# Adaptive layer-norm block: initial load of the conditioning columns, order of the split modulation sums on PE, and the output tail of the last token tile

A Trainium2 kernel in raw Bass, reviewed for correctness before it was run.

## The reference

~~~python
import numpy as np
import jax
import jax.numpy as jnp
def _softmax(x, axis=-1):
    return jax.nn.softmax(x, axis=axis)
def _gelu(x):
    return jax.nn.gelu(x, approximate=True)
def _silu(x):
    return jax.nn.silu(x)
def _sigmoid(x):
    return jax.nn.sigmoid(x)
def _layernorm(x, axis=-1, eps=1e-05):
    m = jnp.mean(x, axis=axis, keepdims=True)
    v = jnp.var(x, axis=axis, keepdims=True)
    return (x - m) / jnp.sqrt(v + eps)
def _scatter_add(tgt, idx, src, axis=0):
    return tgt.at[idx].add(src)
def _segment_sum(src, seg, n):
    return jax.ops.segment_sum(src, seg, n)
kernel_name = 'mk_adaln_d1_jaxref_r4_f33fa8'
def setup_inputs(seed: int=0):
    np.random.seed(seed)
    _w = jnp.asarray
    def _L0_attn_setup():
        import jax, jax.numpy as jnp
        import numpy as np
        B, T, C, H = (4, 1024, 512, 16)
        Dh = C // H
        def _feature_map(x):
            return jax.nn.elu(x) + 1.0
        key = jax.random.key(seed)
        ks = jax.random.split(key, 7)
        s = 0.02
        return {'x': jax.random.normal(ks[0], (B, T, C), dtype=jnp.float32), 'cos': jax.random.uniform(ks[1], (T, Dh), dtype=jnp.float32), 'sin': jax.random.uniform(ks[2], (T, Dh), dtype=jnp.float32), 'Wq': jax.random.normal(ks[3], (C, C), dtype=jnp.float32) * s, 'Wk': jax.random.normal(ks[4], (C, C), dtype=jnp.float32) * s, 'Wv': jax.random.normal(ks[5], (C, C), dtype=jnp.float32) * s, 'Wo': jax.random.normal(ks[6], (C, C), dtype=jnp.float32) * s}
    _L0_attn_in = _L0_attn_setup()
    def _L0_ffn_setup():
        import jax, jax.numpy as jnp
        import numpy as np
        IN_F, OUT_F = (512, 512)
        N_EXPERTS, RANK, TOP_K = (8, 128, 2)
        key = jax.random.key(seed)
        k_x, k_r, k_a, k_b = jax.random.split(key, 4)
        hidden_states = jax.random.normal(k_x, (4, 1024, IN_F), dtype=jnp.float32)
        router_w = jax.random.normal(k_r, (IN_F, N_EXPERTS), dtype=jnp.float32) * IN_F ** (-0.5)
        Wa = jax.random.normal(k_a, (N_EXPERTS, IN_F, RANK), dtype=jnp.float32) * IN_F ** (-0.5)
        Wb = jax.random.normal(k_b, (N_EXPERTS, RANK, OUT_F), dtype=jnp.float32) * RANK ** (-0.5)
        return {'hidden_states': hidden_states, 'router_w': router_w, 'Wa': Wa, 'Wb': Wb}
    _L0_ffn_in = _L0_ffn_setup()
    _L0_c = _w((lambda *s: np.random.randn(*s).astype(np.float32) * 0.05)(2, 512))
    _L0_wmod = _w((lambda *s: np.random.randn(*s).astype(np.float32) * 0.05)(512, 6 * 512) * 512 ** (-0.5))
    _d = {'L0_attn_x': _L0_attn_in['x'], 'L0_attn_cos': _L0_attn_in['cos'], 'L0_attn_sin': _L0_attn_in['sin'], 'L0_attn_Wq': _L0_attn_in['Wq'], 'L0_attn_Wk': _L0_attn_in['Wk'], 'L0_attn_Wv': _L0_attn_in['Wv'], 'L0_attn_Wo': _L0_attn_in['Wo'], 'L0_ffn_router_w': _L0_ffn_in['router_w'], 'L0_ffn_Wa': _L0_ffn_in['Wa'], 'L0_ffn_Wb': _L0_ffn_in['Wb'], 'L0_c': _L0_c, 'L0_wmod': _L0_wmod}
    _x0 = _d['L0_attn_x']
    _d['L0_attn_x'] = jax.random.normal(jax.random.fold_in(jax.random.key(seed), 1), (2, 1024, 512), dtype=_x0.dtype)
    del _x0
    return _d
def reference(L0_attn_x, L0_attn_cos, L0_attn_sin, L0_attn_Wq, L0_attn_Wk, L0_attn_Wv, L0_attn_Wo, L0_ffn_router_w, L0_ffn_Wa, L0_ffn_Wb, L0_c, L0_wmod):
    def _L0_attn_ref(x, cos, sin, Wq, Wk, Wv, Wo):
        import jax, jax.numpy as jnp
        import numpy as np
        B, T, C, H = (4, 1024, 512, 16)
        Dh = C // H
        def _feature_map(x):
            return jax.nn.elu(x) + 1.0
        b, t, c = x.shape
        h, dh = (H, c // H)
        def proj(W):
            y = jnp.einsum('btc,oc->bto', x, W)
            return y.reshape(b, t, h, dh).transpose(0, 2, 1, 3)
        q = _feature_map(proj(Wq))
        k = _feature_map(proj(Wk))
        v = proj(Wv)
        kv = jnp.einsum('bhtd,bhte->bhde', k, v)
        z = 1.0 / (jnp.einsum('bhtd,bhd->bht', q, k.sum(axis=2)) + 1e-06)
        out = jnp.einsum('bhtd,bhde,bht->bhte', q, kv, z)
        out = out.transpose(0, 2, 1, 3).reshape(b, t, c)
        return jnp.einsum('btc,oc->bto', out, Wo)
    def _L0_ffn_ref(hidden_states, router_w, Wa, Wb):
        import jax, jax.numpy as jnp
        import numpy as np
        IN_F, OUT_F = (512, 512)
        N_EXPERTS, RANK, TOP_K = (8, 128, 2)
        B, S, D = hidden_states.shape
        x = hidden_states.reshape(-1, D)
        norm = jnp.maximum(jnp.linalg.norm(x, axis=-1, keepdims=True), 1e-12)
        router_logits = x / norm @ router_w
        routing_weights = jax.nn.softmax(router_logits.astype(jnp.float32), axis=-1)
        rw, selected_experts = jax.lax.top_k(routing_weights, TOP_K)
        rw = rw / jnp.sum(rw, axis=-1, keepdims=True)
        rw = rw.astype(hidden_states.dtype)
        combine = jnp.sum(jax.nn.one_hot(selected_experts, N_EXPERTS, dtype=rw.dtype) * rw[..., None], axis=1)
        out = jnp.zeros((x.shape[0], OUT_F), dtype=hidden_states.dtype)
        for e in range(N_EXPERTS):
            out = out + combine[:, e, None] * (x @ Wa[e] @ Wb[e])
        return out.reshape(B, S, OUT_F)
    x = L0_attn_x
    mod = (_silu(L0_c) @ L0_wmod).reshape(L0_c.shape[0], 6, 1, -1)
    sa, ca, ga, sb, cb, gb = (mod[:, 0], mod[:, 1], mod[:, 2], mod[:, 3], mod[:, 4], mod[:, 5])
    ga = (2 * (ga >= 0) - 1) * jnp.maximum(jnp.abs(ga), 0.25)
    gb = (2 * (gb >= 0) - 1) * jnp.maximum(jnp.abs(gb), 0.25)
    h = _layernorm(x, axis=-1) * (1 + ca) + sa
    x = x + ga * _L0_attn_ref(h, L0_attn_cos, L0_attn_sin, L0_attn_Wq, L0_attn_Wk, L0_attn_Wv, L0_attn_Wo)
    h = _layernorm(x, axis=-1) * (1 + cb) + sb
    x = x + gb * _L0_ffn_ref(h, L0_ffn_router_w, L0_ffn_Wa, L0_ffn_Wb)
    return x
_drawn_inputs = setup_inputs
def setup_inputs(seed=0):
    import zlib
    import numpy as np
    out = dict(_drawn_inputs(seed))
    spreads = {}
    factors = {'L0_attn_Wq': 8.0, 'L0_attn_Wk': 8.0, 'L0_attn_Wv': 6.904, 'L0_attn_Wo': 7.57}
    for name, (base, spread) in spreads.items():
        noise = np.random.default_rng([zlib.crc32(name.encode()), seed]).standard_normal(out[name].shape)
        drawn = base * np.exp(spread * noise) if base else spread * noise
        out[name] = jnp.asarray(drawn.astype(out[name].dtype))
    for name, factor in factors.items():
        out[name] = (out[name] * factor).astype(out[name].dtype)
    return out
~~~

## The kernel before

This version passed the check below.

Parts that the change does not touch are left out, as marked.

~~~python
from contextlib import ExitStack
import concourse.bass as bass
from concourse import mybir
ALU = mybir.AluOpType
ACT = mybir.ActivationFunctionType
AX = mybir.AxisListType
F32 = mybir.dt.float32
F32R = mybir.dt.float32r
U32 = mybir.dt.uint32
P = 128
LN_EPS = 1e-5
DEN_EPS = 1e-6
NORM_FLOOR = 1e-12
GATE_FLOOR = 0.25
KB = 1024
CA, SA, SB, CB, GA, GB = range(6)
IN_WMOD = [1, 0, 3, 4, 2, 5]
Q, K, V = range(3)
def adaln_block(nc, x, c_cols, wq, wk, wv, wo, router, wa, wb, wmod, out):
    TOK, C = x.shape
    B = c_cols.shape[2]
    E, R, _ = wb.shape
    KC = C // P
    NT = TOK // P
    TB = NT // B
    DH = 32
    H = C // DH
    NB = E * R // C
    EPB = E // NB
# ... lines 30 to 34 left out
    BASE = 16512
    ROW = C * 4
    WQKV_AT = BASE
    WO_AT = WQKV_AT + 2 * 3 * KC * ROW
    XQ_AT = WO_AT + KC * ROW
    U_AT = XQ_AT + NT * ROW
    WA_AT = U_AT + 2 * B * KC * ROW
    MODS_AT = WA_AT + 2 * KC * NB * ROW
    STAGE_AT = MODS_AT + 6 * B * ROW
    SMALL_AT = STAGE_AT + 13 * ROW
# ... lines 45 to 115 left out
    logit_lo = small("logit_lo", [P, E])
    logits = small("logits", [P, E])
    top = small("top", [P, 8])
    top_at = small("top_at", [P, 8], U32)
    top_at_f = small("top_at_f", [P, 2])
    gap = small("gap", [P, 1])
    ratio = small("ratio", [P, 1])
    ratio_1 = small("ratio_1", [P, 1])
    weight = small("weight", [P, 2])
    combine_0 = small("combine_0", [P, E])
    combine_1 = small("combine_1", [P, E])
    combine = small("combine", [P, E])
    with ExitStack() as ctx:
        banks = [ctx.enter_context(nc.psum_tensor(f"bank{n}", [P, C], F32)) for n in range(8)]
        k_ps, v_ps, q_ps, hT_ps, kv_ps, ksum_ps = banks[:6]
        mod_ps = banks[6:8]
        direct_ps = {CA: ksum_ps, SA: kv_ps}
        m_ps = [banks[6:8] + [q_ps, kv_ps], banks[6:8] + [k_ps, v_ps]]
        up_ps = banks[0:2]
        attn_ps, t_ps, ffn_ps, logit_ps = banks[2:6]
        sT_ps = banks[6:8]
        def sem(name):
            return ctx.enter_context(nc.semaphore(name))
        c_in, wo_in, router_in, wa_in, wb_in = (sem(s) for s in ("c_in", "wo_in", "router_in", "wa_in", "wb_in"))
        ca_in, sa_in = ([sem(f"{row}_in{g}") for g in range(2)] for row in ("ca", "sa"))
        sb_in, wmod_in = sem("sb_in"), sem("wmod_in")
        w_in = {j: sem(f"w_in{j}") for j in (Q, K, V)}
        x_in = [sem(f"x_in{n}") for n in range(4)]
        x_again = sem("x_again")
        out_done = sem("out_done")
        const_step, const_ready, ident_ready = sem("const_step"), sem("const_ready"), sem("ident_ready")
        c_exp, silu_step, silu_ready, silu_wide_ready = (sem(s) for s in ("c_exp", "silu_step", "silu_ready", "silu_wide_ready"))
        mod_step, mod_acc_ready, mod_mm, mod_ready = (sem(s) for s in ("mod_step", "mod_acc_ready", "mod_mm", "mod_ready"))
        mod_begun, mod_hi_ready, mod_lo_ready = sem("mod_begun"), sem("mod_hi_ready"), sem("mod_lo_ready")
        gate_step, gates_ready, wo_gated = sem("gate_step"), sem("gates_ready"), sem("wo_gated")
        w_hi_ready, w_lo_ready = sem("w_hi_ready"), sem("w_lo_ready")
        router_hi_ready, router_ready = sem("router_hi_ready"), sem("router_ready")
        wa_hi_ready, wa_ready = sem("wa_hi_ready"), sem("wa_ready")
        wb_hi_ready, wb_ready = sem("wb_hi_ready"), sem("wb_ready")
        bn_ready, stats_ready, var_ready, rstd_ready = (sem(s) for s in ("bn_ready", "stats_ready", "var_ready", "rstd_ready"))
        scaled_ready, h_ready = sem("scaled_ready"), sem("h_ready")
        h_transposed, hT_hi_ready, hT_lo_ready = (sem(s) for s in ("h_transposed", "hT_hi_ready", "hT_lo_ready"))
        k_mm, v_mm, q_mm, kv_mm = (sem(s) for s in ("k_mm", "v_mm", "q_mm", "kv_mm"))
# ... lines 159 to 171 left out
        sp_passed, pool_passed, dve_passed, act_passed, pe_passed = (
            sem(s) for s in ("sp_passed", "pool_passed", "dve_passed", "act_passed", "pe_passed"))
        def wait(eng, s, value):
            if not (isinstance(value, int) and value <= 0):
                eng.wait_ge(s, value)
        def wait_apart(eng, passed, s, value):
            wait(eng, s, value)
            if not isinstance(value, int):
                eng.sem_inc(passed, 1)
        def cols(j, width=P):
            return slice(j * width, (j + 1) * width)
        def f32(t):
            return t.bitcast(F32)
        LOGITS = 2 * P
        CONSTANTS = 7 + P // DH + E
        TOP2 = 10
        block = ctx.enter_context(nc.Block())
        @block.sync
        def _(sp):
            def load_wmod(n):
                j = IN_WMOD[n]
                return sp.dma_start(wmod_raw[:, n, :, :], chunked(wmod[:, cols(j, C)]))
            def load_wo(b):
                return sp.dma_start(wo_f[:], chunked(wo)).then_inc(wo_in, 16)
            sp.dma_start(c_sb[:], c_cols).then_inc(c_in, 16)
            for n, arrived in ((CA, ca_in), (SA, sa_in)):
                for g in range(2):
                    k = slice(g * KC // 2, (g + 1) * KC // 2)
                    sp.dma_start(wmod_raw[:, n, k, :], chunked(wmod[:, cols(IN_WMOD[n], C)])[:, k, :]).then_inc(arrived[g], 16)
            sp.dma_start(xq[:, 0, :], x_t[:, 0, :]).then_inc(x_in[0], 16)
            for j, w in ((K, wk), (V, wv), (Q, wq)):
                sp.dma_start(raw[:, j, :, :], chunked(w)).then_inc(w_in[j], 16)
                if j == V:
                    sp.dma_start(xq[:, 1, :], x_t[:, 1, :]).then_inc(x_in[1], 16)
            load_wmod(SB).then_inc(sb_in, 16)
            sp.dma_start(xq[:, 2:TB, :], x_t[:, 2:TB, :]).then_inc(x_in[2], 16)
            for n in (CB, GA, GB):
                load_wmod(n).then_inc(wmod_in, 16)
            load_wo(0)
            sp.dma_start(router_raw[:], router).then_inc(router_in, 16)
            sp.dma_start(wa_raw[:], chunked(wa)).then_inc(wa_in, 16)
            sp.dma_start(xq[:, TB:NT, :], x_t[:, TB:NT, :]).then_inc(x_in[3], 16)
            sp.wait_ge(m_mm, KC)
            load_wo(1)
            def reload_x(n):
                sp.wait_ge(qz_ready, n + 1)
                sp.dma_start(xq[:, n, :], x_t[:, n, :]).then_inc(x_again, 16)
                wait_apart(sp, sp_passed, x_again, 16 * (n + 1))
            def store(n):
                sp.wait_ge(out_ready, n + 1)
                sp.dma_start(out_t[:, n, :], xq[:, n, :]).then_inc(out_done, 16)
            reload_x(0)
            sp.wait_ge(q_mm, NT)
            sp.dma_start(wb_raw[:], wb.rearrange("e r c -> r e c")).then_inc(wb_in, 16)
            LAG = 4
            with sp.Fori(1, LAG) as n:
                reload_x(n)
            with sp.Fori(LAG, NT) as n:
                reload_x(n)
                store(n - LAG)
            with sp.Fori(NT - LAG, NT - 1) as n:
                store(n)
            sp.wait_ge(last_out_ready, 1)
            sp.dma_start(out_t[:, NT - 1, :], xq[:, NT - 1, :]).then_inc(out_done, 16)
            sp.wait_ge(out_done, 16 * NT)
        @block.gpsimd
        def _(pool):
            nc.gpsimd.memset(ident[:], 1.0).then_inc(const_step, 1)
            pool.wait_ge(const_step, 1)
            nc.gpsimd.affine_select(out=ident[:], in_=ident[:], compare_op=ALU.is_equal, fill=0.0, base=0,
                                    pattern=[[-1, P]], channel_multiplier=1).then_inc(ident_ready, 1)
            pool.wait_ge(ident_ready, 1)
            pool.wait_ge(const_ready, CONSTANTS)
            def inverse_std(m):
                pool.wait_ge(stats_ready, m + 1)
                wait_apart(pool, pool_passed, h_ready, m)
                nc.gpsimd.tensor_scalar(var_eps[:], mean_var[:, 1:2], LN_EPS, None, ALU.add).then_inc(var_ready, 1)
                pool.wait_ge(var_ready, m + 1)
                nc.gpsimd.tensor_tensor(rstd[:], var_eps[:], minus_half[:], ALU.pow).then_inc(rstd_ready, 1)
            inverse_std(0)
            def add_k(i, first):
                pool.wait_ge(k_ready, i + 1)
                if first:
                    wait(pool, ksum_mm, i // TB)
                    nc.gpsimd.tensor_copy(k_acc[:], k_sb[:]).then_inc(k_added, 1)
                else:
                    pool.wait_ge(k_added, i)
                    nc.gpsimd.tensor_tensor(k_acc[:], k_acc[:], k_sb[:], ALU.add).then_inc(k_added, 1)
            def split_wa(t):
                here = cols(t, C) if isinstance(t, int) else bass.ts(t, C)
# ... lines 262 to 265 left out
            def gate_wo(b):
                pool.wait_ge(wo_in, 16 * (b + 1))
                pool.wait_ge(gates_ready, 2)
                nc.gpsimd.tensor_tensor(wo_f[:], wo_f[:], mods[:, GA, b, :].unsqueeze(1).broadcast_to((P, KC, C)),
                                        ALU.mult).then_inc(wo_gated, 1)
            def rest_of_mod(d, b):
                pool.wait_ge(mod_hi_ready, d + 1 - B)
                nc.gpsimd.tensor_tensor(mod_acc_lo[b][:], mod_acc[b][:], f32(mod_acc_hi[b][:]),
                                        ALU.subtract).then_inc(mod_lo_ready, 1)
            for b in range(B):
                i = b * TB
# ... lines 277 to 314 left out
            def add_ffn(n):
                pool.wait_ge(ffn_ready, n + 1)
                nc.gpsimd.tensor_tensor(xq[:, n, :], xq[:, n, :], ffn[:], ALU.add).then_inc(out_ready, 1)
            def step(i, has_prev, has_next):
                if has_next:
                    inverse_std(NT + i + 1)
                    inverse_norm(i + 1)
                if has_prev:
                    add_ffn(i - 1)
            inverse_std(NT)
            inverse_norm(0)
            step(0, False, True)
            for g in range(2):
                e = slice(g * E // 2, (g + 1) * E // 2)
                pool.wait_ge(wb_hi_ready, g + 1)
                nc.gpsimd.tensor_tensor(wb_lo[:, e, :], wb_raw[:, e, :], f32(wb_hi[:, e, :]),
                                        ALU.subtract).then_inc(wb_ready, 1)
            with pool.Fori(1, NT - 3) as i:
                step(i, True, True)
            for i in range(NT - 3, NT):
                step(i, True, i + 1 < NT)
        @block.scalar
        def _(act):
            act.wait_ge(c_in, 16)
            nc.scalar.activation(exp_c[:], c_sb[:], ACT.Exp, scale=-1.0).then_inc(c_exp, 1)
            def split_w(j):
                act.wait_ge(w_in[j], 16)
                nc.scalar.activation(w_hi[:, j, :, :], raw[:, j, :, :], ACT.Copy).then_inc(w_hi_ready, 1)
            def spread_mod(u, bank, n, b):
                wait_apart(act, act_passed, mod_mm, u + 1)
                nc.scalar.activation(mods[:, n, b, :], bank[:], ACT.Identity,
                                     bias=mod_bias[:, bass.ds(n, 1)]).then_inc(mod_ready, 1)
            def split_hT(m, last_read=None):
                act.wait_ge(h_transposed, m + 1)
                if last_read is not None:
                    act.wait_ge(*last_read)
                for g in range(2):
                    nc.scalar.activation(hT_hi[:, cols(g, C // 2)], hT_ps[:, cols(g, C // 2)], ACT.Copy).then_inc(hT_hi_ready, 1)
            act.wait_ge(const_ready, CONSTANTS)
            spread_mod(0, mod_ps[0], CA, 0)
            spread_mod(1, mod_ps[1], SA, 0)
            split_w(K)
            split_hT(0)
            split_w(V)
            spread_mod(2, direct_ps[CA], CA, 1)
            spread_mod(3, direct_ps[SA], SA, 1)
            split_w(Q)
            def phi_parts_k(i):
                act.wait_ge(k_mm, i + 1)
                wait(act, k_ready, i)
                nc.scalar.activation(exp_k[:], k_ps[:], ACT.Exp)
                nc.scalar.activation(relu_k[:], k_ps[:], ACT.Relu).then_inc(k_parts, 1)
            def copy_v(i):
                act.wait_ge(v_mm, i + 1)
                wait(act, kv_mm, i)
                nc.scalar.activation(v_sb[:], v_ps[:], ACT.Copy).then_inc(v_ready, 1)
            def phi_parts_q(i):
                act.wait_ge(q_mm, i + 1)
                wait(act, q_ready, i)
                nc.scalar.activation(exp_q[:], q_ps[:], ACT.Exp)
                nc.scalar.activation(relu_q[:], q_ps[:], ACT.Relu).then_inc(q_parts, 1)
            def split_mod(d, b):
                act.wait_ge(mod_acc_ready, d + 1)
                nc.scalar.activation(mod_acc_hi[b][:], mod_acc[b][:], ACT.Copy).then_inc(mod_hi_ready, 1)
            def begin_mod(n):
                for b in range(B):
                    nc.scalar.activation(mod_acc[b][:], wmod_raw[:, n, 0, :], ACT.Copy,
                                         scale=silu_c[:, 0, b:b + 1]).then_inc(mod_begun, 1)
            def tile(i, row=None, k_done=False, d=None):
                if not k_done:
                    phi_parts_k(i)
# ... lines 386 to 397 left out
            def sum_k_out(b):
                act.wait_ge(ksum_mm, b + 1)
                act.wait_ge(h_ready, (b + 1) * TB)
                nc.scalar.activation(mods[:, CA, b, :], ksum_ps[:], ACT.Copy).then_inc(ksum_ready, 1)
            def split_m(b):
                for j in range(KC):
# ... lines 404 to 420 left out
            def split_qz(n):
                act.wait_ge(qz_transposed, n + 1)
                wait(act, attn_mm, n)
                nc.scalar.activation(qzT_hi[:], t_ps[:], ACT.Copy).then_inc(qzT_hi_ready, 1)
            def square_sum(n):
                act.wait_ge(h_ready, NT + n + 1)
                wait(act, norm_ready, n)
                nc.scalar.activation(square[:], h[:], ACT.Square, accum_out=sq_sum[:]).then_inc(sq_ready, 1)
            def copy_logits_T(i):
# ... lines 430 to 434 left out
            def split_wb(g):
                act.wait_ge(wb_in, 16)
                e = slice(g * E // 2, (g + 1) * E // 2)
                nc.scalar.activation(wb_hi[:, e, :], wb_raw[:, e, :], ACT.Copy).then_inc(wb_hi_ready, 1)
            def split_sT(i):
                for j in range(NB):
                    act.wait_ge(s_transposed, NB * i + j + 1)
                    nc.scalar.activation(sT_hi[:, j * EPB:(j + 1) * EPB, :], sT_ps[j][:], ACT.Copy).then_inc(sT_hi_ready, 1)
            def first_steps():
                split_wb(0)
# ... lines 445 to 482 left out
        def _(dve):
            nc.vector.memset(head_mask[:], 0.0).then_inc(const_ready, 1)
            dve.wait_ge(const_ready, 1)
            for j in range(P // DH):
                nc.vector.memset(head_mask[cols(j, DH), cols(j, DH)], 1.0).then_inc(const_ready, 1)
            nc.vector.memset(ones[:], 1.0).then_inc(const_ready, 1)
            nc.vector.memset(minus_half[:], -0.5).then_inc(const_ready, 1)
# ... lines 490 to 492 left out
            dve.wait_ge(const_ready, CONSTANTS - 3)
            nc.vector.tensor_copy(ones_r[:], ones[:]).then_inc(const_ready, 1)
            for n in (CA, CB):
                nc.vector.memset(mod_bias[:, n:n + 1], 1.0).then_inc(const_ready, 1)
            dve.wait_ge(const_ready, CONSTANTS)
            dve.wait_ge(c_exp, 1)
            nc.vector.tensor_scalar(exp_c[:], exp_c[:], 1.0, None, ALU.add).then_inc(silu_step, 1)
            dve.wait_ge(silu_step, 1)
            nc.vector.reciprocal(exp_c[:], exp_c[:]).then_inc(silu_step, 1)
# ... lines 502 to 595 left out
            def mask_kv(b):
                dve.wait_ge(kv_mm, (b + 1) * TB)
                wait(dve, m_mm, b * KC)
                nc.vector.tensor_tensor(kv_sb[:].rearrange("p (j e) -> p j e", e=P),
                                        kv_ps[:].rearrange("p (j e) -> p j e", e=P),
                                        head_mask[:].unsqueeze(1).broadcast_to((P, KC, P)),
                                        ALU.mult).then_inc(kv_ready, 1)
            def rest_of_m(b, chunks=range(KC)):
                for j in chunks:
# ... lines 605 to 633 left out
            def normalise_q(n):
                ksum = mods[:, CA, n // TB, :]
                wait(dve, q_ksum_ready, n)
                nc.vector.tensor_tensor(q_ksum[:], xq[:, n, :], ksum, ALU.mult).then_inc(q_ksum_ready, 1)
                dve.wait_ge(q_ksum_ready, n + 1)
                nc.vector.tensor_reduce(den[:], q_ksum[:].rearrange("p (h d) -> p h d", d=DH), AX.X,
                                        ALU.add).then_inc(den_step, 1)
                dve.wait_ge(den_step, 3 * n + 1)
                nc.vector.tensor_scalar(den_eps[:], den[:], DEN_EPS, None, ALU.add).then_inc(den_step, 1)
                dve.wait_ge(den_step, 3 * n + 2)
                nc.vector.reciprocal(z[:], den_eps[:]).then_inc(den_step, 1)
                dve.wait_ge(den_step, 3 * n + 3)
                wait(dve, qz_transposed, n)
                nc.vector.tensor_tensor(qz[:].rearrange("p (h d) -> p h d", d=DH),
                                        xq[:, n, :].rearrange("p (h d) -> p h d", d=DH),
                                        z[:].unsqueeze(2).broadcast_to((P, H, DH)), ALU.mult).then_inc(qz_ready, 1)
            def rest_of_qz(n):
                dve.wait_ge(qzT_hi_ready, n + 1)
                nc.vector.tensor_tensor(qzT_lo[:], t_ps[:], f32(qzT_hi[:]), ALU.subtract).then_inc(qzT_lo_ready, 1)
            def add_attention(n):
                dve.wait_ge(attn_mm, n + 1)
                dve.wait_ge(x_again, 16 * (n + 1))
                nc.vector.tensor_tensor(xq[:, n, :], xq[:, n, :], attn_ps[:], ALU.add).then_inc(x1_ready, 1)
                wait_apart(dve, dve_passed, x1_ready, n + 1)
            def norm_2(n, between=None):
                b = n // TB
                statistics(NT + n, xq[:, n, :])
                if between is not None:
                    rest_of_qz(between)
                wait(dve, sq_ready, n)
                modulate(NT + n, xq[:, n, :], mods[:, CB, b, :], mods[:, SB, b, :])
            def top2(n):
# ... lines 666 to 668 left out
                nc.vector.tensor_scalar(logit_lo[:], logit_ps[:, LOGITS + E:LOGITS + 2 * E], inv_norm[:, 0:1], None,
                                        ALU.mult).then_inc(top2_step, 1)
                dve.wait_ge(top2_step, base + 1)
                nc.vector.scalar_tensor_tensor(out=logits[:], in0=logit_ps[:, LOGITS:LOGITS + E], scalar=inv_norm[:, 0:1],
                                               in1=logit_lo[:], op0=ALU.mult, op1=ALU.add).then_inc(logits_ready, 1)
                wait_apart(dve, dve_passed, logits_ready, n + 1)
                nc.vector.max(out=top[:], in_=logits[:]).then_inc(top2_step, 1)
# ... lines 676 to 680 left out
                dve.wait_ge(ratio_ready, n + 1)
                nc.vector.tensor_scalar(ratio_1[:], ratio[:], 1.0, None, ALU.add).then_inc(top2_step, 1)
                dve.wait_ge(top2_step, base + 6)
                nc.vector.reciprocal(weight[:, 0:1], ratio_1[:]).then_inc(top2_step, 1)
                dve.wait_ge(top2_step, base + 7)
                nc.vector.tensor_tensor(weight[:, 1:2], ratio[:], weight[:, 0:1], ALU.mult).then_inc(top2_step, 1)
                dve.wait_ge(top2_step, base + 8)
                nc.vector.tensor_scalar(combine_0[:], expert_no[:], top_at_f[:, 0:1], weight[:, 0:1],
                                        ALU.is_equal, ALU.mult)
                nc.vector.tensor_scalar(combine_1[:], expert_no[:], top_at_f[:, 1:2], weight[:, 1:2],
                                        ALU.is_equal, ALU.mult).then_inc(top2_step, 1)
                dve.wait_ge(top2_step, base + 9)
                nc.vector.tensor_tensor(combine[:], combine_0[:], combine_1[:], ALU.add).then_inc(top2_step, 1)
                dve.wait_ge(top2_step, base + 10)
            def scale_up(n):
                dve.wait_ge(up_mm, n + 1)
                wait(dve, s_transposed, NB * n)
                for j in range(NB):
                    last = nc.vector.tensor_tensor(
                        s_sb[:, cols(j, C)].rearrange("p (e r) -> p e r", r=R),
                        up_ps[j][:].rearrange("p (e r) -> p e r", r=R),
                        combine[:, j * EPB:(j + 1) * EPB].unsqueeze(2).broadcast_to((P, EPB, R)), ALU.mult)
                last.then_inc(s_ready, 1)
            def rest_of_s(n):
                for j in range(NB):
                    dve.wait_ge(sT_hi_ready, NB * n + j + 1)
                    last = nc.vector.tensor_tensor(sT_lo[:, j * EPB:(j + 1) * EPB, :],
                                                   sT_ps[j][:].rearrange("p (e t) -> p e t", t=P),
                                                   f32(sT_hi[:, j * EPB:(j + 1) * EPB, :]), ALU.subtract)
                last.then_inc(sT_lo_ready, 1)
            def gate_ffn(n):
                dve.wait_ge(ffn_mm, n + 1)
                wait(dve, out_ready, n)
                nc.vector.tensor_tensor(ffn[:], ffn_ps[:], mods[:, GB, n // TB, :], ALU.mult).then_inc(ffn_ready, 1)
            def step(i, has_prev, has_next, has_second, has_third):
                top2(i)
# ... lines 717 to 741 left out
            top2(0)
            scale_up(0)
            rest_of_hT(NT + 1)
            dve.wait_ge(ksum_ready, B)
            normalise_q(2)
            rest_of_s(0)
            top2(1)
            rest_of_qz(2)
            normalise_q(3)
            add_attention(2)
            norm_2(2)
            rest_of_qz(3)
            scale_up(1)
            gate_ffn(0)
            rest_of_hT(NT + 2)
            normalise_q(4)
            rest_of_s(1)
            with dve.Fori(2, NT - 3) as i:
                step(i, True, True, True, True)
            for i in range(NT - 3, NT):
                step(i, True, i + 1 < NT, i + 2 < NT, i + 3 < NT)
            gate_ffn(NT - 1)
            dve.wait_ge(ffn_ready, NT)
            nc.vector.tensor_tensor(xq[:, NT - 1, :], xq[:, NT - 1, :], ffn[:], ALU.add).then_inc(last_out_ready, 1)
        @block.tensor
        def _(pe):
            mm = nc.tensor.matmul
            def sum_mod(d, b):
                if not isinstance(d, int):
                    pe.wait_ge(mod_lo_ready, d + 1 - B)
                    pe.wait_ge(mod_ready, d + 1)
                    mm(mod_ps[b][:], ones_r[:], mod_acc_hi[b][:], start=True, stop=False)
                    mm(mod_ps[b][:], ones_r[:], mod_acc_lo[b][:], start=False, stop=True).then_inc(mod_mm, 1)
                    return
                pe.wait_ge(mod_acc_ready, d + 1)
                mm(mod_ps[b][:], ones[:], mod_acc[b][:], start=True, stop=True).then_inc(mod_mm, 1)
            def mod_direct(n, chunks, arrived):
                for k in chunks:
                    if k % (KC // 2) == 0:
                        pe.wait_ge(arrived[k // (KC // 2)], 16)
                    last = mm(direct_ps[n][:], silu_wide[:, k, :], wmod_raw[:, n, k, :], start=(k == 0), stop=(k == KC - 1))
                return last
            def transpose_h(m):
                pe.wait_ge(h_ready, m + 1)
                for k in range(KC):
                    last = nc.tensor.transpose(hT_ps[:, cols(k)], h[:, cols(k)], ident[:])
                last.then_inc(h_transposed, 1)
            def project(dst, hi, lo, w_hi_of, w_lo_of, second_half=None, lo_ready=None, w_lo_ready=None):
                passes = [(hi, w_hi_of, None), (hi, w_lo_of, w_lo_ready), (lo, w_hi_of, lo_ready)]
                if w_lo_ready is not None:
                    passes = [passes[0], passes[2], passes[1]]
                for part, w_of, ready in passes:
                    if ready is not None:
                        pe.wait_ge(*ready)
                    for k in range(KC):
                        if k == KC // 2 and second_half is not None:
                            pe.wait_ge(*second_half)
                            second_half = None
# ... lines 800 to 809 left out
            sum_mod(1, 1)
            mod_direct(CA, range(KC - 1, KC), ca_in).then_inc(mod_mm, 1)
            mod_direct(SA, range(KC // 2), sa_in)
            pe.wait_ge(ident_ready, 1)
            transpose_h(0)
            mod_direct(SA, range(KC // 2, KC), sa_in).then_inc(mod_mm, 1)
            def times_k(i):
                pe.wait_ge(hT_hi_ready, 2 * i + 1)
                wait(pe, k_parts, i)
                first = isinstance(i, int) and i == 0
                if first:
                    pe.wait_ge(w_hi_ready, 1)
                project_h(K, k_ps, second_half=(hT_hi_ready, 2 * i + 2), lo_ready=(hT_lo_ready, i + 1), w_lo_ready=(w_lo_ready, 1) if first else None).then_inc(k_mm, 1)
            def times_v(i):
                wait(pe, v_ready, i)
                first = isinstance(i, int) and i == 0
                if first:
                    pe.wait_ge(w_hi_ready, 2)
                project_h(V, v_ps, w_lo_ready=(w_lo_ready, 2) if first else None).then_inc(v_mm, 1)
            def times_q(i):
                wait(pe, q_parts, i)
                first = isinstance(i, int) and i == 0
                if first:
                    pe.wait_ge(w_hi_ready, 3)
                project_h(Q, q_ps, w_lo_ready=(w_lo_ready, 3) if first else None).then_inc(q_mm, 1)
            def add_kv(i, t):
                pe.wait_ge(k_ready, i + 1)
                pe.wait_ge(v_ready, i + 1)
                if t == 0:
                    pe.wait_ge(mod_ready, 4)
                    wait(pe, kv_ready, i // TB)
                    wait(pe, m_ready, i // TB * KC)
                for j in range(KC):
                    last = mm(kv_ps[:, cols(j)], v_sb[:, cols(j)], k_sb[:, cols(j)],
                              start=(t == 0 and j == 0), stop=(t == TB - 1), skip_group_check=True)
                last.then_inc(kv_mm, 1)
            def rest_of_tile(i, t=None, d=None):
                if d is not None:
                    for b in range(B):
                        sum_mod(d + b, b)
                times_v(i)
                transpose_h(i + 1)
                if isinstance(i, int) and i == TB:
                    pe.wait_ge(m_ready, KC)
                times_q(i)
                add_kv(i, t)
            def tile(i, t=None, d=None):
                times_k(i)
                rest_of_tile(i, t, d)
            def sum_k(b):
                pe.wait_ge(k_added, (b + 1) * TB)
                wait(pe, ksum_ready, b)
                mm(ksum_ps[:], ones[:], k_acc[:], start=True, stop=True).then_inc(ksum_mm, 1)
            def make_m(b):
                pe.wait_ge(wo_gated, b + 1)
                pe.wait_ge(q_parts, (b + 1) * TB)
                pe.wait_ge(v_ready, (b + 1) * TB)
                pe.wait_ge(kv_ready, b + 1)
                wait(pe, m_ready, b * KC)
                for j in range(KC):
                    mm(m_ps[b][j][:], kv_sb[:, cols(j)], wo_f[:, j, :], start=True, stop=True).then_inc(m_mm, 1)
            times_k(0)
            times_v(0)
# ... lines 873 to 886 left out
            def transpose_qz(n, bank_read):
# ... lines 888 to 890 left out
                for k in range(KC):
                    last = nc.tensor.transpose(t_ps[:, cols(k)], qz[:, cols(k)], ident[:])
                last.then_inc(qz_transposed, 1)
            def attention(n):
                b = n // TB
                pe.wait_ge(qzT_hi_ready, n + 1)
                wait(pe, x1_ready, n)
                project(attn_ps[:], qzT_hi, qzT_lo, lambda k: m_hi[:, b, k, :], lambda k: m_lo[:, b, k, :],
                        lo_ready=(qzT_lo_ready, n + 1)).then_inc(attn_mm, 1)
            def experts_up(i, midway=None):
                pe.wait_ge(hT_hi_ready, 2 * (NT + i) + 1)
                wait(pe, logits_ready, i)
                wait(pe, s_ready, i)
                for k in range(KC):
                    if k == KC // 2:
# ... lines 906 to 909 left out
                    if k == 1:
                        pe.wait_ge(hT_lo_ready, NT + i + 1)
                        for c in range(KC):
                            for part in (hT_hi, hT_lo):
                                last = mm(logit_ps[0:2 * E, 0:P], router_2[:, c, :], part[:, cols(c)],
                                          start=(c == 0 and part is hT_hi), stop=(c == KC - 1 and part is hT_lo))
                        last.then_inc(logit_T_mm, 1)
                        if midway is not None:
                            midway()
# ... lines 919 to 921 left out
                for k in range(KC):
                    for j in range(NB):
                        last = mm(up_ps[j][:], hT_lo[:, cols(k)], wa_hi[:, k, cols(j, C)], start=False, stop=(k == KC - 1))
                last.then_inc(up_mm, 1)
            def experts_down(n, midway=None):
                wait(pe, ffn_ready, n)
                for e in range(E):
                    if e % EPB == 0:
                        pe.wait_ge(sT_hi_ready, NB * n + e // EPB + 1)
                    mm(ffn_ps[:], sT_hi[:, e, :], wb_hi[:, e, :], start=(e == 0), stop=False)
                    mm(ffn_ps[:], sT_hi[:, e, :], wb_lo[:, e, :], start=False, stop=False)
                if midway is not None:
                    midway()
                pe.wait_ge(sT_lo_ready, n + 1)
                for e in range(E):
                    last = mm(ffn_ps[:], sT_lo[:, e, :], wb_hi[:, e, :], start=False, stop=(e == E - 1))
                last.then_inc(ffn_mm, 1)
            def transpose_s(i):
                pe.wait_ge(s_ready, i + 1)
                wait(pe, sT_lo_ready, i)
                for e in range(E):
                    last = nc.tensor.transpose(sT_ps[e // EPB][:, cols(e % EPB)], s_sb[:, cols(e)], ident[:])
                    if e % EPB == EPB - 1:
                        last.then_inc(s_transposed, 1)
            def first_steps():
                experts_up(0)
# ... lines 948 to 970 left out
            times_v(NT - 1)
            transpose_qz(0, (hT_lo_ready, NT))
            times_q(NT - 1)
            add_kv(NT - 1, TB - 1)
            sum_k(1)
            pe.wait_ge(m_ready, KC)
            pe.wait_ge(q_parts, NT)
            attention(0)
            transpose_qz(1, (qzT_lo_ready, 1))
            make_m(1)
            pe.wait_ge(qzT_lo_ready, 2)
            transpose_h(NT)
            attention(1)
            pe.wait_ge(router_ready, 1)
            pe.wait_ge(wa_ready, TB)
            pe.wait_ge(m_ready, B * KC)
            first_steps()
            with pe.Fori(2, NT - 3) as i:
                step(i, True, True, True)
            for i in range(NT - 3, NT):
                step(i, True, i + 1 < NT, i + 2 < NT)
            experts_down(NT - 1)
def kernel(L0_attn_x, L0_attn_cos, L0_attn_sin, L0_attn_Wq, L0_attn_Wk, L0_attn_Wv, L0_attn_Wo,
           L0_ffn_router_w, L0_ffn_Wa, L0_ffn_Wb, L0_c, L0_wmod):
    import concourse.bacc as bacc
    import numpy as np
    from concourse.bass_utils import run_bass_kernel_spmd
    def dense(a):
        return np.ascontiguousarray(a)
    x = np.asarray(L0_attn_x)
    c = np.asarray(L0_c)
    experts, features, rank = L0_ffn_Wa.shape
    chunks = features // P
    arrays = {
        "x": dense(x.reshape(-1, features)),
        "c_cols": dense(c.T.reshape(chunks, P, -1).transpose(1, 0, 2)),
        "wq": dense(np.asarray(L0_attn_Wq).T),
        "wk": dense(np.asarray(L0_attn_Wk).T),
        "wv": dense(np.asarray(L0_attn_Wv).T),
        "wo": dense(np.asarray(L0_attn_Wo).T),
        "router": dense(np.asarray(L0_ffn_router_w).reshape(chunks, P, -1).transpose(1, 0, 2)),
        "wa": dense(np.asarray(L0_ffn_Wa).transpose(1, 0, 2).reshape(features, experts * rank)),
        "wb": dense(L0_ffn_Wb),
# ... lines 1014 to 1016 left out
    args = [nc.dram_tensor(name, a.shape, mybir.dt.from_np(a.dtype), kind="ExternalInput").ap()
            for name, a in arrays.items()]
    out = nc.dram_tensor("out", arrays["x"].shape, F32, kind="ExternalOutput").ap()
# ... lines 1020 to 1023 left out
~~~

## The change

The change shortens both ends of the kernel and a wait in its middle. The small `c_sb` load moves to the Activation queue, so it no longer sits in front of the weight loads on SP. The modulation sums issue both high-part matmuls first, so PE works while Pool still computes the low parts. The last tile's expert down-projection runs as two column halves in two PSUM banks, so gating, the residual add and the store of the first half overlap the matmuls of the second.

~~~diff
--- before.py
+++ after.py
@@ -133,8 +133,9 @@
         m_ps = [banks[6:8] + [q_ps, kv_ps], banks[6:8] + [k_ps, v_ps]]
         up_ps = banks[0:2]
         attn_ps, t_ps, ffn_ps, logit_ps = banks[2:6]
         sT_ps = banks[6:8]
+        last_ps = [ffn_ps, attn_ps]
         def sem(name):
             return ctx.enter_context(nc.semaphore(name))
         c_in, wo_in, router_in, wa_in, wb_in = (sem(s) for s in ("c_in", "wo_in", "router_in", "wa_in", "wb_in"))
         ca_in, sa_in = ([sem(f"{row}_in{g}") for g in range(2)] for row in ("ca", "sa"))
@@ -192,9 +193,8 @@
                 j = IN_WMOD[n]
                 return sp.dma_start(wmod_raw[:, n, :, :], chunked(wmod[:, cols(j, C)]))
             def load_wo(b):
                 return sp.dma_start(wo_f[:], chunked(wo)).then_inc(wo_in, 16)
-            sp.dma_start(c_sb[:], c_cols).then_inc(c_in, 16)
             for n, arrived in ((CA, ca_in), (SA, sa_in)):
                 for g in range(2):
                     k = slice(g * KC // 2, (g + 1) * KC // 2)
                     sp.dma_start(wmod_raw[:, n, k, :], chunked(wmod[:, cols(IN_WMOD[n], C)])[:, k, :]).then_inc(arrived[g], 16)
@@ -230,11 +230,13 @@
                 reload_x(n)
                 store(n - LAG)
             with sp.Fori(NT - LAG, NT - 1) as n:
                 store(n)
-            sp.wait_ge(last_out_ready, 1)
-            sp.dma_start(out_t[:, NT - 1, :], xq[:, NT - 1, :]).then_inc(out_done, 16)
-            sp.wait_ge(out_done, 16 * NT)
+            for g in range(2):
+                sp.wait_ge(last_out_ready, g + 1)
+                half = cols(g, C // 2)
+                sp.dma_start(out_t[:, NT - 1, half], xq[:, NT - 1, half]).then_inc(out_done, 16)
+            sp.wait_ge(out_done, 16 * (NT + 1))
         @block.gpsimd
         def _(pool):
             nc.gpsimd.memset(ident[:], 1.0).then_inc(const_step, 1)
             pool.wait_ge(const_step, 1)
@@ -334,8 +336,9 @@
             for i in range(NT - 3, NT):
                 step(i, True, i + 1 < NT)
         @block.scalar
         def _(act):
+            act.dma_start(c_sb[:], c_cols).then_inc(c_in, 16)
             act.wait_ge(c_in, 16)
             nc.scalar.activation(exp_c[:], c_sb[:], ACT.Exp, scale=-1.0).then_inc(c_exp, 1)
             def split_w(j):
                 act.wait_ge(w_in[j], 16)
@@ -759,23 +762,30 @@
             with dve.Fori(2, NT - 3) as i:
                 step(i, True, True, True, True)
             for i in range(NT - 3, NT):
                 step(i, True, i + 1 < NT, i + 2 < NT, i + 3 < NT)
-            gate_ffn(NT - 1)
-            dve.wait_ge(ffn_ready, NT)
-            nc.vector.tensor_tensor(xq[:, NT - 1, :], xq[:, NT - 1, :], ffn[:], ALU.add).then_inc(last_out_ready, 1)
+            wait(dve, out_ready, NT - 1)
+            for g in range(2):
+                half = cols(g, C // 2)
+                dve.wait_ge(ffn_mm, NT + g)
+                nc.vector.tensor_tensor(ffn[:, half], last_ps[g][:, half], mods[:, GB, B - 1, half], ALU.mult).then_inc(ffn_ready, 1)
+                dve.wait_ge(ffn_ready, NT + g)
+                nc.vector.tensor_tensor(xq[:, NT - 1, half], xq[:, NT - 1, half], ffn[:, half],
+                                        ALU.add).then_inc(last_out_ready, 1)
         @block.tensor
         def _(pe):
             mm = nc.tensor.matmul
             def sum_mod(d, b):
-                if not isinstance(d, int):
-                    pe.wait_ge(mod_lo_ready, d + 1 - B)
-                    pe.wait_ge(mod_ready, d + 1)
-                    mm(mod_ps[b][:], ones_r[:], mod_acc_hi[b][:], start=True, stop=False)
-                    mm(mod_ps[b][:], ones_r[:], mod_acc_lo[b][:], start=False, stop=True).then_inc(mod_mm, 1)
-                    return
                 pe.wait_ge(mod_acc_ready, d + 1)
                 mm(mod_ps[b][:], ones[:], mod_acc[b][:], start=True, stop=True).then_inc(mod_mm, 1)
+            def sum_split_mods(d):
+                pe.wait_ge(mod_ready, d + B)
+                pe.wait_ge(mod_hi_ready, d)
+                for b in range(B):
+                    mm(mod_ps[b][:], ones_r[:], mod_acc_hi[b][:], start=True, stop=False)
+                for b in range(B):
+                    pe.wait_ge(mod_lo_ready, d + b + 1 - B)
+                    mm(mod_ps[b][:], ones_r[:], mod_acc_lo[b][:], start=False, stop=True).then_inc(mod_mm, 1)
             def mod_direct(n, chunks, arrived):
                 for k in chunks:
                     if k % (KC // 2) == 0:
                         pe.wait_ge(arrived[k // (KC // 2)], 16)
@@ -844,10 +854,9 @@
                               start=(t == 0 and j == 0), stop=(t == TB - 1), skip_group_check=True)
                 last.then_inc(kv_mm, 1)
             def rest_of_tile(i, t=None, d=None):
                 if d is not None:
-                    for b in range(B):
-                        sum_mod(d + b, b)
+                    sum_split_mods(d)
                 times_v(i)
                 transpose_h(i + 1)
                 if isinstance(i, int) and i == TB:
                     pe.wait_ge(m_ready, KC)
@@ -988,9 +997,22 @@
             with pe.Fori(2, NT - 3) as i:
                 step(i, True, True, True)
             for i in range(NT - 3, NT):
                 step(i, True, i + 1 < NT, i + 2 < NT)
-            experts_down(NT - 1)
+            n = NT - 1
+            pe.wait_ge(ffn_ready, n)
+            for g in range(2):
+                half = cols(g, C // 2)
+                for e in range(E):
+                    if g == 0 and e % EPB == 0:
+                        pe.wait_ge(sT_hi_ready, NB * n + e // EPB + 1)
+                    mm(last_ps[g][:, half], sT_hi[:, e, :], wb_hi[:, e, half], start=(e == 0), stop=False)
+                    mm(last_ps[g][:, half], sT_hi[:, e, :], wb_lo[:, e, half], start=False, stop=False)
+                if g == 0:
+                    pe.wait_ge(sT_lo_ready, n + 1)
+                for e in range(E):
+                    last = mm(last_ps[g][:, half], sT_lo[:, e, :], wb_hi[:, e, half], start=False, stop=(e == E - 1))
+                last.then_inc(ffn_mm, 1)
 def kernel(L0_attn_x, L0_attn_cos, L0_attn_sin, L0_attn_Wq, L0_attn_Wk, L0_attn_Wv, L0_attn_Wo,
            L0_ffn_router_w, L0_ffn_Wa, L0_ffn_Wb, L0_c, L0_wmod):
     import concourse.bacc as bacc
     import numpy as np
~~~

## The check

The check is the build for the chip, then a run in the instruction-level simulator with its race detector on. The run must end, and the outputs must be finite and agree with the reference within bounds. The ways it can end:

A. it passes
B. a data race: two accesses to the same memory (SBUF, PSUM or DRAM) that nothing orders, a PSUM bank conflict among them
C. a semaphore race: a wait that different increments can meet, or an increment or clear that is not ordered with a wait and can change what the wait sees
D. deadlock or hang: instructions wait on each other for ever, whether the build finds the cycle, the simulator stops, or the run times out
E. NaN or inf turns up in an output or on the way
F. wrong values: finite, but they differ from the reference by more than the check allows
G. a read of memory that was never written or still holds another tile's data, or an access out of bounds
H. the build refuses the kernel: no space, an operand or instruction that the hardware rules do not allow, or a check of the builder such as low-precision accumulation
I. the chip stops the program with an error

## The review, before the run

Sizes: C=512, KC=4, B=2, NT=16, TB=8, E=8, and two 256-column halves.

**PSUM of the last tile.** `last_ps = [ffn_ps, attn_ps]` puts half 0 in bank 4 and half 1 in bank 2.
- Bank 4 was last read by `gate_ffn(14)`, which raises `ffn_ready` to 15. PE waits `pe.wait_ge(ffn_ready, n)` with n=15.
- Bank 2 has no wait beside its new write. Its last reader is `add_attention(15)`, after which DVE waits on `x1_ready` at 16.
- `norm_2(15)`, `top2(15)` and `scale_up(15)` follow on DVE, and `scale_up(15)` raises `s_ready` to 16. PE waits for that value in `transpose_s(15)`, before the tail, so the reuse of bank 2 is ordered transitively.
- DVE reads bank 4 while PE writes bank 2, so there is no bank collision.
- Each half has its own `start=(e == 0)`. The Trainium skill, "PSUM — Partial Sum Buffer", says a starting matmul clears the written-bits of the whole bank. No other group is open in either bank, and DVE reads only the columns that were written.

**Tail counts.**
- `ffn_mm` is 15 after `experts_down(14)`, then 16 and 17. DVE waits `NT + g`, which is 16 and 17.
- `ffn_ready` is 15, then 16 and 17, and the waits are 16 and 17.
- `last_out_ready` goes to 1 and 2, and SP waits `g + 1`.
- `out_done` gets 15 loop stores and two halves, so 17·16, which equals `16 * (NT + 1)`. That wait needs every increment, so no subset can meet it.

**Tail buffers.**
- `ffn` is still read by Pool in `add_ffn(14)`. `wait(dve, out_ready, NT - 1)` covers both half writes.
- The add of half 0 and the gating of half 1 touch disjoint columns.
- The first store reads `xq[:, 15, 0:256]` while DVE works on columns 256 to 511, so these are disjoint too.
- `mods[:, GB, B - 1, half]` matches `15 // TB = 1`.
- `sT_hi_ready` and `sT_lo_ready` are waited for in half 0 and still hold in half 1. `wb_hi` and `wb_lo` are resident. All three partial products remain.

**`sum_split_mods`.** The numbering `d + 1 - B` implies split rows start at d=2, with four spreads already done.
- `mod_ready` must cover every earlier spread, 4 + (d−2) = d+2. The wait is `d + B`, the same as the old wait for b=1.
- `mod_hi_ready` counts d after both splits of the row, and the wait is `d`.
- The low waits are d−1 and d, as before.
- `mod_mm` still rises on low part 0 and then low part 1. Its first increment now implies more completed reads than before, so overwrites of `mod_acc_hi` and `mod_acc_lo` stay protected.
- The two open groups are in different banks, a form `experts_up` already uses with `up_ps[j]`.
- The old integer path remains for d=0 and 1. An integer d in `rest_of_tile` would not fit the existing low-part numbering.

**Least trusted place.** `pe.wait_ge(mod_hi_ready, d)` now demands both splits before either `mod_mm` increment. If ACT's `tile` ran split 0, spread 0, split 1, spread 1, ACT would wait on `mod_mm` while PE waited on split 1. Those ACT lines are not shown. The old PE code already needed both splits before `times_v`, and ACT's `copy_v` needs `times_v`. Splitting both before spreading is the natural order, but this cannot be closed by a quoted line.

**`c_sb` load.** ACT issues it and then waits `c_in` at 16 before the `Exp`. DVE's visible path follows through `c_exp`. The Trainium skill, "DMA: Bandwidth & Descriptors", treats plain loads from SP and ACT as the same hardware path, so the build should accept it.

**Shapes and numerics.** Matmuls with 256 output columns, starting at byte 0 or 1024 of a bank, are legal. The terms of each output and their order are unchanged. No new memory is read before it is written.

Chances: A 0.89, B 0.03, C 0.01, D 0.04, E 0.005, F 0.01, G 0.005, H 0.01, I 0.00.

Forecast: A.

## The result

The version passed the check.

## An earlier try

An earlier version of this change failed with a data race:

~~~text
PsumBankConflict: PSUM bank conflict (core 0): DVE READ(bank4) and the earlier PE WRITE(bank4) both use PSUM bank 4, partitions 0-31, and nothing orders them: the earlier instruction is PE instruction #2119 and engine DVE is only synchronized with PE instructions through #2100. Two engines may not access one 2048-byte PSUM bank within the same 32-partition quadrant at the same time, reads included and whether or not their bytes overlap (here partitions 0-127 on PE and 0-127 on DVE): the bank is one single-ported RAM per partition and the hardware does not arbitrate. On trn2 the NEFF runs to completion and NRT reports TRAINIUM_NC_ERROR_TYPE_PSUM_COLLISION (NRT_EXEC_COMPLETED_WITH_ERR, code 1004), a colliding read can return corrupted data and a colliding Activation or DVE write is mostly dropped; measured for every pairing of a PE write, an Activation read or write and a DVE read or write in one block, clean across quadrants and across banks. Order the two with a semaphore wait, or put them on different banks. (neuron-cc's scheduler fences such pairs, in a pass concourse does not run; Tile serializes the accesses to each PSUM bank.)
[cut]
~~~

From that version to this one:

~~~diff
--- before.py
+++ after.py
@@ -128,18 +128,19 @@
     with ExitStack() as ctx:
         banks = [ctx.enter_context(nc.psum_tensor(f"bank{n}", [P, C], F32)) for n in range(8)]
         k_ps, v_ps, q_ps, hT_ps, kv_ps, ksum_ps = banks[:6]
         mod_ps = banks[6:8]
         direct_ps = {CA: ksum_ps, SA: kv_ps}
         m_ps = [banks[6:8] + [q_ps, kv_ps], banks[6:8] + [k_ps, v_ps]]
         up_ps = banks[0:2]
         attn_ps, t_ps, ffn_ps, logit_ps = banks[2:6]
         sT_ps = banks[6:8]
+        last_ps = [ffn_ps, attn_ps]
         def sem(name):
             return ctx.enter_context(nc.semaphore(name))
         c_in, wo_in, router_in, wa_in, wb_in = (sem(s) for s in ("c_in", "wo_in", "router_in", "wa_in", "wb_in"))
         ca_in, sa_in = ([sem(f"{row}_in{g}") for g in range(2)] for row in ("ca", "sa"))
         sb_in, wmod_in = sem("sb_in"), sem("wmod_in")
         w_in = {j: sem(f"w_in{j}") for j in (Q, K, V)}
         x_in = [sem(f"x_in{n}") for n in range(4)]
         x_again = sem("x_again")
         out_done = sem("out_done")
@@ -760,19 +761,19 @@
             rest_of_s(1)
             with dve.Fori(2, NT - 3) as i:
                 step(i, True, True, True, True)
             for i in range(NT - 3, NT):
                 step(i, True, i + 1 < NT, i + 2 < NT, i + 3 < NT)
             wait(dve, out_ready, NT - 1)
             for g in range(2):
                 half = cols(g, C // 2)
                 dve.wait_ge(ffn_mm, NT + g)
-                nc.vector.tensor_tensor(ffn[:, half], ffn_ps[:, half], mods[:, GB, B - 1, half], ALU.mult).then_inc(ffn_ready, 1)
+                nc.vector.tensor_tensor(ffn[:, half], last_ps[g][:, half], mods[:, GB, B - 1, half], ALU.mult).then_inc(ffn_ready, 1)
                 dve.wait_ge(ffn_ready, NT + g)
                 nc.vector.tensor_tensor(xq[:, NT - 1, half], xq[:, NT - 1, half], ffn[:, half],
                                         ALU.add).then_inc(last_out_ready, 1)
         @block.tensor
         def _(pe):
             mm = nc.tensor.matmul
             def sum_mod(d, b):
                 pe.wait_ge(mod_acc_ready, d + 1)
                 mm(mod_ps[b][:], ones[:], mod_acc[b][:], start=True, stop=True).then_inc(mod_mm, 1)
@@ -998,26 +999,24 @@
             for i in range(NT - 3, NT):
                 step(i, True, i + 1 < NT, i + 2 < NT)
             n = NT - 1
             pe.wait_ge(ffn_ready, n)
             for g in range(2):
                 half = cols(g, C // 2)
                 for e in range(E):
                     if g == 0 and e % EPB == 0:
                         pe.wait_ge(sT_hi_ready, NB * n + e // EPB + 1)
-                    mm(ffn_ps[:, half], sT_hi[:, e, :], wb_hi[:, e, half], start=(e == 0 and g == 0), stop=False,
-                       skip_group_check=True)
-                    mm(ffn_ps[:, half], sT_hi[:, e, :], wb_lo[:, e, half], start=False, stop=False, skip_group_check=True)
+                    mm(last_ps[g][:, half], sT_hi[:, e, :], wb_hi[:, e, half], start=(e == 0), stop=False)
+                    mm(last_ps[g][:, half], sT_hi[:, e, :], wb_lo[:, e, half], start=False, stop=False)
                 if g == 0:
                     pe.wait_ge(sT_lo_ready, n + 1)
                 for e in range(E):
-                    last = mm(ffn_ps[:, half], sT_lo[:, e, :], wb_hi[:, e, half], start=False, stop=(e == E - 1),
-                              skip_group_check=True)
+                    last = mm(last_ps[g][:, half], sT_lo[:, e, :], wb_hi[:, e, half], start=False, stop=(e == E - 1))
                 last.then_inc(ffn_mm, 1)
 def kernel(L0_attn_x, L0_attn_cos, L0_attn_sin, L0_attn_Wq, L0_attn_Wk, L0_attn_Wv, L0_attn_Wo,
            L0_ffn_router_w, L0_ffn_Wa, L0_ffn_Wb, L0_c, L0_wmod):
     import concourse.bacc as bacc
     import numpy as np
     from concourse.bass_utils import run_bass_kernel_spmd
     def dense(a):
         return np.ascontiguousarray(a)
     x = np.asarray(L0_attn_x)
~~~

## Which parts matter

Each of these was run through the same check:

- the change without its part at lines 234 to 338 (from `sp.wait_ge(last_out_ready, 1)`) of the kernel before: deadlocked ("DeadlockException: Deadlock detected! / simulate(): machine quiescent with 14 timeline(s) still parked — deadlock: /   core 0 I-149: parked on SemWait { wait: SyncWait { sync_type: semaphore, id: 167, ant_name: Some("m_mm"), wait_mode: sem_ge_imm, wait_value: Some(4), wait_reg: None }, receive_overhead_ns: 0 }")
- the change without its part at lines 848 to 992 (from `for b in range(B):`) of the kernel before: failed with a data race ("RaceCondition: Single-core race (core 0) / READ(mod_acc0_77) without proper synchronization with prior op WRITE(mod_acc_lo0_82) which is Pool instruction #15, but this READ is only synchronized with Pool instructions through #14. / Prior Instruction I-271 :  PL TensorTensor wait:S[mod_hi_ready]>=1 out=[dt.float32r@mod_acc_lo0_82_set:[[512, 128], [1, 512]]] in=[dt.float32@mod_acc0_77_set:[[512, 128], [1, 512]], dt.float32@mod_acc_hi0_80_set:[[512, 128], [1, 512]]] op=AluOpType.subtract  update:S[mod_lo_ready]++1")

## Why

**The last tile's PSUM banks.** This is the riskiest place, and the earlier try decides it.
- That version put both halves in `ffn_ps`, bank 4. DVE gated half 0 while PE was still multiplying half 1 into the same bank.
- The tool reported `DVE READ(bank4) and the earlier PE WRITE(bank4)`, with PE instruction #2119 unordered and DVE synchronized only through #2100. Half 1 is 24 matmuls (8·2 + 8), so an instruction 19 past the last synchronized one fits inside it.
- Disjoint columns did not help, because the rule is per bank and 32-partition quadrant.
- The only differences shown are `last_ps = [ffn_ps, attn_ps]` and what follows from it. Half 1 now goes to bank 2, so DVE reads bank 4 while PE writes bank 2. Each half opens its own group with `start=(e == 0)`.

**Reuse of bank 2.** No wait stands beside half 1's first write.
- The last reader, `add_attention(15)`, is followed by `wait_apart(dve, dve_passed, x1_ready, n + 1)`. Its result feeds `norm_2(15)`, the projections of that tile and then `scale_up(15)`.
- NB is 2 and EPB is 4, so half 0 waits for `sT_hi_ready` at 31. ACT raises that only after `s_transposed` reaches 31, and PE's transposes get there only after `s_ready` reaches 16.
- That wait precedes half 1 in PE order. A bank whose last reader was not upstream of it would need its own wait (not run).

**Tail counts.**
- `ffn_mm` rises to 16 and 17 against `dve.wait_ge(ffn_mm, NT + g)`.
- `wait(dve, out_ready, NT - 1)` lets Pool finish reading `ffn` for tile 14 before either half overwrites it.
- `out_done` receives 15 loop stores plus two halves, 17·16 = 272, which equals `16 * (NT + 1)`. Leaving the old 256 could have let the wait pass before every store had landed (not run).

**The split modulation sums.** The run without lines 848 to 992 keeps the old calls to `sum_mod`, which is now only the fp32 form and has no wait on `mod_lo_ready`.
- It fails on a `READ(mod_acc0_77)` against Pool's `WRITE(mod_acc_lo0_82)`. The message treats the two names as overlapping memory. The layout lines are left out, so shared bytes are an inference, and the reading instruction is not printed. The fp32 `sum_mod` matmul fits.
- The final code reads `mod_acc_hi` after `pe.wait_ge(mod_hi_ready, d)`, and each low part after `pe.wait_ge(mod_lo_ready, d + b + 1 - B)`.
- `pe.wait_ge(mod_ready, d + B)` equals the strictest old wait and protects both `mod_ps` banks.
- That run also removed PE's new tail, so it says nothing about the tail by itself.

**The `c_sb` load.** The run without lines 234 to 338 drops the new ACT load while the SP load stays deleted.
- Nothing then raises `c_in`. ACT is held at `act.wait_ge(c_in, 16)`, its first visible instruction.
- The printed waiter is on `m_mm` at 4, which matches SP's `sp.wait_ge(m_mm, KC)`. `m_mm` is raised by PE's `make_m(0)`, which needs `q_parts` and `v_ready`, both raised by ACT. SP is therefore a downstream victim.
- That run also kept SP's old tail, which lies behind that wait and was never reached.

**Not settled.** No run isolates `out_ready`, the `out_done` total, or `mod_hi_ready` at `d` rather than `d - 1`. ACT's order of splits and spreads is left out; the pass shows only that it does not deadlock. No timing is shown.

## On a chip

The page "PSUM — Partial Sum Buffer" measured different banks as clean on silicon, so the bank 4 and bank 2 split should carry over. Nothing shown gives a chip run, so the rounding of the `float32r` high and low parts and any time saved stay open. DMAs from SP and ACT share the same 16 engines, so the moved `c_sb` load gains no bandwidth of its own.

## The review in hindsight

The forecast of A was right. The deciding step was "DVE reads bank 4 while PE writes bank 2, so there is no bank collision", together with tracing bank 2's last reader through `add_attention(15)` and `s_ready`. The earlier try shows that the first of these was the real hazard.

One link was looser than it needed to be. The review placed `transpose_s(15)` "before the tail", though the body of PE's `step` is left out. The tail's own wait on `sT_hi_ready` at 31 proves that placement from visible lines.

The doubt about `mod_hi_ready` and ACT's order was labelled as one that could not be closed by a quoted line, and it got a small chance. That was fair.

## What to carry to other kernels

When a result is split into column halves so that one engine reads the first while PE computes the second, put the halves in different PSUM banks; disjoint columns of one bank still conflict. Then find the last access to the borrowed bank by each other engine, reads and writes alike, follow a chain of waits from each to the first new write, and check that no accumulation group is still open there. When a load moves between queues or a helper loses a branch, check that every old caller and waiter moved too: here half of the move deadlocked, and an old call to the reduced helper raced.
